# A change to a kernel

A Trainium2 kernel in raw Bass. Each change is traced through the code before it is run; then its result is given, and at the end why.

## The inputs

The reference program's inputs, by name, type and shape:

~~~text
dense_ctx: float32 [512, 16]
ids: int32 [512, 39]
tbl_0: float32 [125000, 16]
tbl_1: float32 [125000, 16]
tbl_2: float32 [1250, 16]
tbl_3: float32 [1250, 16]
tbl_4: float32 [12500, 16]
tbl_5: float32 [1000, 16]
tbl_6: float32 [1250, 16]
tbl_7: float32 [125000, 16]
tbl_8: float32 [1000, 16]
tbl_9: float32 [1000, 16]
tbl_10: float32 [1000, 16]
tbl_11: float32 [1250, 16]
tbl_12: float32 [1250, 16]
tbl_13: float32 [1250, 16]
tbl_14: float32 [1250, 16]
tbl_15: float32 [1250, 16]
tbl_16: float32 [12500, 16]
tbl_17: float32 [1000, 16]
tbl_18: float32 [12500, 16]
tbl_19: float32 [1000, 16]
tbl_20: float32 [1250, 16]
tbl_21: float32 [125000, 16]
tbl_22: float32 [125000, 16]
tbl_23: float32 [125000, 16]
tbl_24: float32 [1250, 16]
tbl_25: float32 [125000, 16]
tbl_26: float32 [125000, 16]
tbl_27: float32 [1000, 16]
tbl_28: float32 [125000, 16]
tbl_29: float32 [12500, 16]
tbl_30: float32 [12500, 16]
tbl_31: float32 [1000, 16]
tbl_32: float32 [1250, 16]
tbl_33: float32 [12500, 16]
tbl_34: float32 [12500, 16]
tbl_35: float32 [125000, 16]
tbl_36: float32 [1250, 16]
tbl_37: float32 [125000, 16]
tbl_38: float32 [1250, 16]
W_top1: float32 [400, 512]
b_top1: float32 [512]
W_top2: float32 [512, 256]
b_top2: float32 [256]
W_top3: float32 [256, 1]
L0_rec_W0: float32 [128, 1521]
L0_rec_b0: float32 [128]
L0_rec_W1: float32 [128, 4992]
L0_rec_b1: float32 [128]
L0_rec_W2: float32 [128, 4992]
L0_rec_b2: float32 [128]
~~~

## The kernel

This version passes the check below. Parts that the changes do not touch are left out, as marked.

~~~python
from contextlib import ExitStack
import concourse.bass as bass
from concourse import mybir
F32 = mybir.dt.float32
F32R = mybir.dt.float32r
I32 = mybir.dt.int32
ALU = mybir.AluOpType
ACT = mybir.ActivationFunctionType
AX = mybir.AxisListType
P = 128
BATCH, FIELDS, DIM, HID = 512, 39, 16, 128
CTX = 16
TOP1, TOP2 = 512, 256
TILE_B = P // DIM
TILES = 4
GROUP_B = TILE_B * TILES
GROUP_N = P * TILES
GROUPS = BATCH // GROUP_B
NT = GROUPS * TILES
QUARTERS = P // GROUP_B
PER_Q = -(-FIELDS // QUARTERS)
SHORT_Q = FIELDS - PER_Q * (QUARTERS - 1)
COLS = QUARTERS * PER_Q
REPS, CHUNKS = 3, 7
ROWS = REPS * FIELDS
LAST_ROWS = 2 * FIELDS
HALF = (FIELDS - 1) // 2
BANK_F = 4
BANKS = -(-FIELDS // BANK_F)
LAST_F = FIELDS - BANK_F * (BANKS - 1)
GRAM = FIELDS + 1
ACT_BANKS = (1, 2, 4, 5, 7, 8, 9)
DVE_BANKS = (0, 3, 6)
N_ACT, N_DVE = len(ACT_BANKS), len(DVE_BANKS)
ACT_RING, DVE_RING = 4, 2
RING = ACT_RING + DVE_RING
N_ACC = 2
BEGINS = DVE_BANKS[0:N_ACC]
PARTS = N_ACC * BANK_F + 1
DVE_ORDER = (("sum before", 8), ("scale", 0), ("sum before", 9), ("scale", 3), ("sum", 1), ("sum", 2),
             ("sum", 4), ("fold before", 0), ("scale", 6), ("sum", 5), ("sum", 7), ("sum", 6))
SUM_ORDER = (1, 2, 4, 5, 7, 6, 8, 9)
N_SUM = len(SUM_ORDER)
GRAM_AT = 3
GRAM_COPY_AT = 4
GATHERS_OF_TILE = (2, 4, 4, 0)
LAYER0_SLOTS = ((0, 4), (0, 9), (1, 4), (1, 8), (2, 4), (2, 9), (3, 4))
HIGH_SLOT = (3, 4)
FIRST_LAYER0_SLOTS = ((1, 8), (2, 0), (2, 2), (2, 5), (2, 8), (3, 1), (3, 4))
FIRST_DIMS_SLOT, FIRST_THREE_SLOT = (0, 9), (2, 3)
NEXT_TURN_SLOT, NEXT_COPY_SLOT = (0, 0), (0, 0)
NEXT_DIMS = 3
W2_FIRST = 5
W2_SLOTS = ((4, 6), (4, 9), (5, 6), (5, 9), (6, 9))
W2_PIECES = (0, 5, 10)
LOW_AT = 4
Z0_AT = 6
DIMS_SLOT = (0, 2)
THREE_SLOT = (2, 0)
TURN_SLOT = (2, 6)
COPY_SLOT = (2, 7)
WARM = 24
DIMS_TURN = 7
EARLY = 4
PLAIN = 8
SPLIT_RING = 4
CTX_AT = (0, 32, 64)
CTX_ROWS = CTX_AT[2] + CTX
H1_AT, H2_AT = 0, TOP1 // P
CTX_TURN_SLOT, CTX_COPY_SLOT = (1, 1), (1, 2)
def fields_of(m):
    return BANK_F if m < BANKS - 1 else LAST_F
def tower(nc, dense_ctx, ids, table, bases, W_top1, b_top1, W_top2, b_top2, W_top3,
          W0, b0, W1, b1, W2, b2, out):
    ctx = ExitStack()
    with ctx:
        def sb(name, shape, dt=F32):
            return ctx.enter_context(nc.sbuf_tensor(name, shape, dt))
        def pb(name):
            return ctx.enter_context(nc.psum_tensor(name, [P, 512], F32))
        def sem(name):
            return ctx.enter_context(nc.semaphore(name))
        ident = sb("ident", [P, P])
        mask = sb("mask", [P, TILE_B])
        ids_all = sb("ids_all", [P, GROUPS, PER_Q], I32)
        base = sb("base", [P, PER_Q], I32)
        idx = [sb(f"idx{u}", [P, PER_Q], I32) for u in range(2)]
        emb = [sb(f"emb{u}", [P, PER_Q, DIM]) for u in range(2)]
        embq = [sb(f"embq{u}", [P, DIM, PER_Q]) for u in range(2)]
        embt = sb("embt", [2 * GROUP_B, DIM, COLS])
        x0t = [sb(f"x0t{u}", [P, TILES, COLS]) for u in range(2)]
        x0a = sb("x0a", [P, TILES, COLS])
        x0t3 = sb("x0t3", [P, TILES, ROWS])
        x0r = sb("x0r", [ROWS, GROUP_N])
        late = sb("late", [P, CHUNKS * GROUP_N])
        x1h = [sb(f"x1h{u}", [P, GROUP_N], F32R) for u in range(2)]
        x1l = [sb(f"x1l{u}", [P, GROUP_N], F32R) for u in range(2)]
        w0t = sb("w0t", [ROWS, CHUNKS, HID])
        w1h = sb("w1h", [P, FIELDS * HID], F32R)
        w1l = sb("w1l", [P, FIELDS * HID], F32R)
        w2t = sb("w2t", [P, FIELDS, HID])
        b1c = sb("b1c", [P, HID])
        acc = [sb(f"acc{u}", [P, HID, PARTS]) for u in range(2)]
        x2 = [sb(f"x2_{u}", [P, HID]) for u in range(2)]
        bdiag = [sb(f"bdiag{u}", [P, TILE_B, GRAM]) for u in range(2)]
        spare = [sb(f"spare{i}", [P, BATCH], F32R) for i in range(8)]
        ctx_w = sb("ctx_w", [CTX_ROWS, TOP1], F32R)
        ctx_x = sb("ctx_x", [CTX_ROWS, BATCH], F32R)
        gram = sb("gram", [P, GRAM, BATCH])
        z0raw = sb("z0raw", [P, BATCH])
        b0c = sb("b0c", [P, 1])
        b2c = sb("b2c", [P, 1])
        b0s = sb("b0s", [P, 1])
        b2s = sb("b2s", [P, 1])
        wt3 = sb("wt3", [P, TOP2 // P])
        bt1 = sb("bt1", [P, TOP1 // P])
        bt2 = sb("bt2", [P, TOP2 // P])
        dctx = sb("dctx", [P, BATCH // P, CTX_ROWS])
        yrow = x0r[0:1, :]
        flat = gram[:, :, :].rearrange("p c b -> p (c b)")
        w1raw = flat[:, 0:FIELDS * HID]
        w0raw = flat[:, 10240:10240 + FIELDS * FIELDS]
        w0sym = flat[:, 12288:12288 + CHUNKS * ROWS]
        pairs = late[0:ROWS, :].rearrange("p (c n) -> p c n", c=CHUNKS)
        wt1 = late[:, 0:3 * TOP1].rearrange("p (c n) -> p c n", c=3)
        wt2 = late[:, 3 * TOP1:3 * TOP1 + TOP1 // P * TOP2].rearrange("p (c n) -> p c n", n=TOP2)
        wt1c = late[0:CTX_ROWS, 5 * GROUP_N:6 * GROUP_N]
        wt1h, wt1l = spare[0:3], spare[3:6]
        z1_at, z2_at = (slice(k * BATCH, (k + 1) * BATCH) for k in range(SPLIT_RING - 2, SPLIT_RING))
        zh = [spare[6][:, :], w1h[:, z1_at], w1h[:, z2_at]]
        zl = [spare[7][:, :], w1l[:, z1_at], w1l[:, z2_at]]
        h1 = [gram[:, H1_AT + c, :] for c in range(TOP1 // P)]
        h2 = [gram[:, H2_AT + c, :] for c in range(TOP2 // P)]
        shifted = [flat[:, 13312 + i * TILES * ROWS:13312 + (i + 1) * TILES * ROWS].rearrange("p (t r) -> p t r", t=TILES)
                   for i in range(4)]
        w2h, w2l = w1h, w1l
        gram_h = [b[:, :] for b in x1h] + [w1h[:, i * BATCH:(i + 1) * BATCH] for i in range(SPLIT_RING - 2)]
        gram_l = [b[:, :] for b in x1l] + [w1l[:, i * BATCH:(i + 1) * BATCH] for i in range(SPLIT_RING - 2)]
        x0d = nc.dram_tensor("x0_scratch", [2, 2 * FIELDS, GROUP_N], F32, kind="Internal").ap()
        yb = [pb(f"yb{i}") for i in range(RING)]
        ya, yd = yb[0:ACT_RING], yb[ACT_RING:RING]
        p0 = pb("p0")
        pq = pb("pq")
        ids_in = sem("ids_in")
        ids_rest = sem("ids_rest")
        idx_ready = sem("idx_ready")
        gathered = [sem(f"gathered{u}") for u in range(2)]
        embq_ready = sem("embq_ready")
        embt_in = sem("embt_in")
        w0_in = sem("w0_in")
        w1_in = sem("w1_in")
        w2_in = [sem(f"w2_in{h}") for h in range(len(W2_PIECES) - 1)]
        w2_turned = sem("w2_turned")
        w2_back = sem("w2_back")
        shifted_ready = sem("shifted_ready")
        shifted_turned = sem("shifted_turned")
        small_in = sem("small_in")
        b1_in = sem("b1_in")
        dense_in = sem("dense_in")
        consts = sem("consts")
        w0_sym = sem("w0_sym")
        w_turned = sem("w_turned")
        w_hi = sem("w_hi")
        w_lo = sem("w_lo")
        sp_waited = sem("sp_waited")
# ... lines 166 to 171 left out
        rolled_in = [sem(f"rolled_in{h}") for h in range(2)]
        pairs_ready = sem("pairs_ready")
        l0_done = sem("l0_done")
        x1h_ready = sem("x1h_ready")
        x1l_ready = sem("x1l_ready")
        z0_ready = sem("z0_ready")
        bank_ready = sem("bank_ready")
        act_scaled = sem("act_scaled")
        dve_scaled = sem("dve_scaled")
        summed = sem("summed")
        x2_ready = sem("x2_ready")
        bdiag_ready = sem("bdiag_ready")
        gram_done = sem("gram_done")
        gram_copied = sem("gram_copied")
        w2_high = sem("w2_high")
        w2_low = sem("w2_low")
        gram_high = sem("gram_high")
        gram_low = sem("gram_low")
        gram_used = sem("gram_used")
        z2_done = sem("z2_done")
        late_clear = sem("late_clear")
        dense_split = sem("dense_split")
        ctx_in = sem("ctx_in")
        ctx_turned = sem("ctx_turned")
        ctx_high = sem("ctx_high")
        ctx_low = sem("ctx_low")
        z0_biased = sem("z0_biased")
        z_high = sem("z_high")
        z_low = sem("z_low")
        z2_low = sem("z2_low")
        bias_ready = sem("bias_ready")
        h1_done = sem("h1_done")
        h1_ready = sem("h1_ready")
        h2_done = sem("h2_done")
        h2_ready = sem("h2_ready")
        y_done = sem("y_done")
        y_ready = sem("y_ready")
        y_out = sem("y_out")
        def y_bank(t, m):
            if m in ACT_BANKS:
                return ya[(t * N_ACT + ACT_BANKS.index(m)) % ACT_RING]
            return yd[(t * N_DVE + DVE_BANKS.index(m)) % DVE_RING]
        def sums_by(T, m):
            return T * N_SUM + SUM_ORDER.index(m) + 1
        def at_least(T, n):
            return not isinstance(T, int) or T >= n
        W_BANKS = -(-FIELDS // 4)
        W0_BANKS = -(-CHUNKS // 4)
        TURNS = W0_BANKS + W_BANKS + W2_FIRST
        def w2_columns(b0, b1):
            return slice(4 * b0 * HID, min(4 * b1, FIELDS) * HID)
        def w2_piece(b):
            return sum(b >= cut for cut in W2_PIECES[1:])
        def w2_before(T, m):
            return sum(slot < (T, m) for slot in W2_SLOTS)
        def split_weights(b):
            j = PLAIN + 4 * b
            return j * HID, min(j + 4, FIELDS) * HID
        W2_SPLITS = -(-(FIELDS - PLAIN) // 4)
        w2flat = w2t[:, :, :].rearrange("p j h -> p (j h)")
        def samples(eng, g, u, quarters):
            for h in quarters:
                eng.dma_start(embt[u * GROUP_B:(u + 1) * GROUP_B, :, h * PER_Q:(h + 1) * PER_Q],
                              embq[u][h * GROUP_B:(h + 1) * GROUP_B, :, :]).then_inc(embt_in, 16)
        def columns(eng, dst, u, done, tiles):
            for t in tiles:
                b = u * GROUP_B + t * TILE_B
                eng.dma_start(dst[:, t, :], embt[b:b + TILE_B, :, :]).then_inc(done, 16)
        block = ctx.enter_context(nc.Block())
        @block.sync
        def _(sp):
# ... lines 243 to 252 left out
            def store_fields(g, u):
                sp.wait_ge(x0r_ready, g + 1)
                sp.dma_start(x0d[u, :, :], x0r[0:2 * FIELDS, :]).then_inc(x0d_out, 16)
            def load_rolled(g, u):
                sp.wait_ge(x0d_out, g * 16)
                for h, (c0, c1) in enumerate(((0, EARLY), (EARLY, CHUNKS))):
                    if h == 1 and at_least(g, 1):
                        sp.wait_ge(l0_done, g)
                    for q in range(REPS):
                        n = c1 - c0 - (1 if q == REPS - 1 and c1 == CHUNKS else 0)
                        first = x0d[u, c0 + CHUNKS * q:c0 + CHUNKS * q + FIELDS, :]
                        row = first.ap[0][0]
                        src = bass.AP(first.tensor, first.offset, [[row, FIELDS], [row, n], [1, GROUP_N]])
                        sp.dma_start(pairs[q * FIELDS:(q + 1) * FIELDS, c0:c0 + n, :], src).then_inc(rolled_in[h], 16)
            def early_columns(g, u):
                if at_least(g, 1):
                    sp.wait_ge(x0t3_ready, g)
                    sp.sem_inc(sp_waited, 1)
                sp.wait_ge(embt_in, (g + 1) * (16 * QUARTERS))
                columns(sp, x0a, u, x0a_in, range(TILES))
            def load_w2(h):
                w = w2_columns(W2_PIECES[h], W2_PIECES[h + 1])
                sp.dma_start(w2flat[:, w], W2[:, w]).then_inc(w2_in[h], 16)
            def prepare(g, u):
                sp.wait_ge(embq_ready, g + 1)
                samples(sp, g, u, range(QUARTERS))
                early_columns(g, u)
                if isinstance(g, int) and g == 2:
                    load_w2(1)
                store_fields(g, u)
                load_rolled(g, u)
            def period(g, u, more=2):
                if more > 0:
                    if at_least(g, 1):
                        sp.wait_ge(act_scaled, g * (TILES * N_ACT))
                        sp.sem_inc(sp_waited, 1)
                        sp.wait_ge(dve_scaled, g * (TILES * N_DVE))
                        sp.sem_inc(sp_waited, 1)
                        sp.wait_ge(bdiag_ready, g * TILES)
                    columns(sp, x0t[1 - u], 1 - u, x0t_in[1 - u], range(TILES))
                if more > 1:
                    prepare(g + 2, u)
# ... lines 295 to 312 left out
            period(GROUPS - 2, 0, 1)
            sp.wait_ge(l0_done, GROUPS)
            sp.dma_start(wt1, W_top1[0:3 * P, :].rearrange("(c p) n -> p c n", p=P)).then_inc(dense_in, 16)
            sp.wait_ge(late_clear, 1)
# ... lines 317 to 323 left out
        def _(pool):
            def rows_of(g, u):
                pool.tensor_tensor(idx[u][:, 0:SHORT_Q], ids_all[:, g, 0:SHORT_Q] if isinstance(g, int) else
                                   ids_all[:, bass.ds(g, 1), 0:SHORT_Q].rearrange("p g i -> p (g i)"),
                                   base[:, 0:SHORT_Q], ALU.add).then_inc(idx_ready, 1)
                n = (QUARTERS - 1) * GROUP_B
                pool.tensor_tensor(idx[u][0:n, SHORT_Q:PER_Q], ids_all[0:n, g, SHORT_Q:PER_Q] if isinstance(g, int) else
                                   ids_all[0:n, bass.ds(g, 1), SHORT_Q:PER_Q].rearrange("p g i -> p (g i)"),
                                   base[0:n, SHORT_Q:PER_Q], ALU.add).then_inc(idx_ready, 1)
            def gather(u, i):
                n = P if i < SHORT_Q else (QUARTERS - 1) * GROUP_B
                pool.indirect_dma_start(emb[u][0:n, i, :], None, table[:, :],
                                        bass.IndirectOffsetOnAxis(idx[u][0:n, i:i + 1], 0)).then_inc(gathered[u], 16)
# ... lines 337 to 355 left out
            for u in range(2):
                if u == 1:
                    pool.wait_ge(ids_rest, 16)
                rows_of(u, u)
                pool.wait_ge(idx_ready, 2 * (u + 1))
                for i in range(PER_Q):
                    if u == 1:
                        pool.wait_ge(w_hi, W0_BANKS + W_BANKS - PER_Q + i + 1)
                    gather(u, i)
            pool.wait_ge(embq_ready, 1)
            rows_of(2, 0)
            pool.wait_ge(idx_ready, 2 * 3)
            for i in range(PER_Q):
                if i < CHUNKS:
                    pool.wait_ge(pairs_ready, i + 1)
                gather(0, i)
            def spread(g, t, u):
                T = g * TILES + t
                if t == 0:
                    pool.wait_ge(x0t_in[u], (g + 2 - u) * (8 * TILES))
                if at_least(T, 2):
                    pool.wait_ge(gram_done, T - 1)
                pool.tensor_tensor(bdiag[t % 2][:, :, 0:FIELDS],
                                   mask[:, :, None].to_broadcast([P, TILE_B, FIELDS]),
                                   x0t[u][:, t, None, 0:FIELDS].to_broadcast([P, TILE_B, FIELDS]),
                                   ALU.mult).then_inc(bdiag_ready, 1)
            def pair_chunk(g, c):
                rows = ROWS if c < CHUNKS - 1 else LAST_ROWS
                if c == 0:
                    pool.wait_ge(x0r_ready, g + 1)
                if c in (0, EARLY):
                    pool.wait_ge(rolled_in[c // EARLY], g * (16 * REPS))
                pool.tensor_tensor(pairs[0:rows, c, :], pairs[0:rows, c, :], x0r[0:rows, :],
                                   ALU.mult).then_inc(pairs_ready, 1)
            def period(g, u, after):
                todo = list(range(PER_Q)) if after > 2 else []
                for t in range(TILES):
                    if t == 0 and after > 2:
                        pool.wait_ge(embq_ready, g + 2)
                        rows_of(g + 3, 1 - u)
                        pool.wait_ge(idx_ready, 2 * (g + 4))
                    spread(g, t, u)
                    for i in range(GATHERS_OF_TILE[t]):
                        if todo:
                            gather(1 - u, todo.pop(0))
                    if t == 0 and after > 0:
                        for c in range(EARLY, CHUNKS):
                            pair_chunk(g + 1, c)
                    if t == TILES - 1 and after > 1:
                        for c in range(EARLY):
                            pair_chunk(g + 2, c)
            for c in range(EARLY):
                pair_chunk(1, c)
            period(0, 0, 3)
            with pool.Fori(0, GROUPS // 2 - 2) as it:
                period(it * 2 + 1, 1, 3)
                period(it * 2 + 2, 0, 3)
            period(GROUPS - 3, 1, 2)
            period(GROUPS - 2, 0, 1)
            pool.wait_ge(l0_done, GROUPS)
            pool.memset(wt1c, 0.0).then_inc(late_clear, 1)
            def split_dense(t):
                if t == 0:
                    pool.wait_ge(dense_in, 16 * 5)
                    for c in range(3):
                        pool.tensor_copy(wt1h[c][:, :], wt1[:, c, :]).then_inc(dense_split, 1)
                if t == 1:
                    pool.wait_ge(dense_split, 3)
                    for c in range(3):
                        pool.tensor_tensor(wt1l[c][:, :], wt1[:, c, :], wt1h[c][:, :].bitcast(F32),
                                           ALU.subtract).then_inc(dense_split, 1)
                if t == 2:
                    low = slice(CTX_AT[2], CTX_AT[2] + CTX)
                    pool.wait_ge(late_clear, 1)
                    pool.tensor_copy(ctx_w[:, :], wt1c).then_inc(dense_split, 1)
                    pool.wait_ge(dense_split, 7)
                    pool.tensor_tensor(ctx_w[low, :], wt1c[low, :], ctx_w[low, :].bitcast(F32), ALU.subtract).then_inc(dense_split, 1)
                    pool.wait_ge(dense_split, 8)
            for t in range(TILES):
                spread(GROUPS - 1, t, 1)
                split_dense(t)
            pool.wait_ge(z_high, 1)
            pool.tensor_tensor(zl[0], z0raw[:, :], zh[0].bitcast(F32), ALU.subtract).then_inc(z_low, 1)
            for b in range(W2_SPLITS):
                lo, hi = split_weights(b)
                pool.wait_ge(w2_high, b + 1)
                pool.tensor_tensor(w2l[:, lo:hi], w2flat[:, lo:hi], w2h[:, lo:hi].bitcast(F32),
                                   ALU.subtract).then_inc(w2_low, 1)
            pool.wait_ge(z_high, 2)
            pool.tensor_tensor(zl[1], gram[:, FIELDS, :], zh[1].bitcast(F32), ALU.subtract).then_inc(z_low, 1)
        @block.scalar
        def _(act):
# ... lines 448 to 453 left out
            def copy_weights(n):
                act.wait_ge(w_turned, n + 1)
                if n < W0_BANKS:
                    for i in range(4 * n, min(4 * n + 4, CHUNKS)):
                        rows = ROWS if i < CHUNKS - 1 else LAST_ROWS
                        op = act.activation(w0t[0:rows, i, :], yb[n % RING][0:rows, (i % 4) * HID:(i % 4 + 1) * HID], ACT.Copy)
                    op.then_inc(w_hi, 1)
                else:
                    j = 4 * (n - W0_BANKS)
                    w = min(4, FIELDS - j) * HID
                    act.activation(w1h[:, j * HID:j * HID + w], yb[n % RING][:, 0:w], ACT.Copy).then_inc(w_hi, 1)
            def copy_fields(g):
                act.wait_ge(x0_turned, g + 1)
                if at_least(g, 1):
                    act.wait_ge(pairs_ready, g * CHUNKS)
                act.activation(x0r[:, :], pq[0:ROWS, :], ACT.Copy).then_inc(x0r_ready, 1)
            def dims_outside(g, half_g, u):
                act.wait_ge(gathered[u], (half_g + 1) * (16 * PER_Q))
                if at_least(g, 2):
                    act.wait_ge(embt_in, (g - 1) * (16 * QUARTERS))
                act.activation(embq[u][:, :, :], emb[u][:, :, :].rearrange("p i d -> p d i"),
                               ACT.Copy).then_inc(embq_ready, 1)
            def three_times(g):
                act.wait_ge(x0a_in, (g + 1) * (16 * TILES))
                if at_least(g, 1):
                    act.wait_ge(x0_turned, g)
                act.activation(x0t3[:, :, :].rearrange("p t (r j) -> p t r j", r=REPS),
                               x0a[:, :, None, 0:FIELDS].to_broadcast([P, TILES, REPS, FIELDS]),
                               ACT.Copy).then_inc(x0t3_ready, 1)
            def shift_fields(c):
                reps = REPS if c < CHUNKS - 1 else REPS - 1
                first = x0t3[:, :, c:c + FIELDS]
                rows, tiles, cols = first.ap
                if c == 0:
                    act.wait_ge(x0t3_ready, 1)
                if c >= len(shifted):
                    act.wait_ge(shifted_turned, c - len(shifted) + 1)
                act.activation(shifted[c % len(shifted)][:, :, 0:reps * FIELDS].rearrange("p t (r j) -> p t r j", r=reps),
                               bass.AP(first.tensor, first.offset, [rows, tiles, [CHUNKS, reps], cols]),
                               ACT.Copy).then_inc(shifted_ready, 1)
            def copy_w2(b):
                w = w2_columns(b, b + 1)
                act.wait_ge(w2_turned, b - W2_FIRST + 1)
                act.activation(w2flat[:, w], pq[:, 0:w.stop - w.start], ACT.Copy).then_inc(w2_back, 1)
            def high_part(g, u):
                act.wait_ge(l0_done, g + 1)
                if at_least(g, 2):
                    act.wait_ge(bank_ready, (g - 1) * (TILES * BANKS))
                act.activation(x1h[u][:, :], p0[:, :], ACT.Identity, bias=b0c[:, :]).then_inc(x1h_ready, 1)
            def copy_gram(T):
                act.wait_ge(gram_done, T + 1)
                act.activation(gram[:, :, bass.ds(T * TILE_B, TILE_B)],
                               pq[:, 0:TILE_B * GRAM].rearrange("p (b c) -> p c b", c=GRAM),
                               ACT.Copy).then_inc(gram_copied, 1)
            def scale(g, t, u, m):
                T = g * TILES + t
                if t == 0 and m == ACT_BANKS[0]:
                    act.wait_ge(x0t_in[u], (g + 2 - u) * (8 * TILES))
                act.wait_ge(bank_ready, T * BANKS + m + 1)
                y = y_bank(t, m)
                for i in range(fields_of(m)):
                    j = BANK_F * m + i
                    part = y[:, i * HID:(i + 1) * HID]
                    op = act.activation(part, part, ACT.Copy, scale=x0t[u][:, t, j:j + 1])
                op.then_inc(act_scaled, 1)
            def period(g, half_g, u, more):
                for t in range(TILES):
                    T = g * TILES + t
                    for m in range(BANKS):
                        if m in ACT_BANKS:
                            scale(g, t, u, m)
                        if more > 0 and (t, m) == HIGH_SLOT:
                            high_part(g + 1, 1 - u)
                        first = isinstance(g, int) and g == 0
                        if more > 1 and (t, m) == (FIRST_DIMS_SLOT if first else DIMS_SLOT):
                            dims_outside(g + 2, half_g + 1, u)
                        if first and (t, m) == NEXT_COPY_SLOT:
                            copy_fields(1)
                        if more > 1 and (t, m) == (FIRST_THREE_SLOT if first else THREE_SLOT):
                            three_times(g + 2)
                        for b, (Tb, mb) in enumerate(W2_SLOTS):
                            if isinstance(g, int) and (Tb + (mb + 1) // BANKS, (mb + 1) % BANKS) == (T, m):
                                copy_w2(W2_FIRST + b)
                        if more > 1 and (t, m) == COPY_SLOT:
                            copy_fields(g + 2)
                        if more == 0 and (t, m) == CTX_COPY_SLOT:
                            act.wait_ge(ctx_turned, 1)
                            act.activation(ctx_x[:, :], p0[0:CTX_ROWS, :], ACT.Copy).then_inc(ctx_high, 1)
                        if more == 0 and (t, m) == THREE_SLOT:
                            act.wait_ge(z0_ready, GROUPS)
                            act.activation(z0raw[:, :], z0raw[:, :], ACT.Identity, bias=b0s[:, :]).then_inc(z0_biased, 1)
                        if more == 0 and (t, m) == COPY_SLOT:
                            act.wait_ge(z0_biased, 1)
                            act.activation(zh[0], z0raw[:, :], ACT.Copy).then_inc(z_high, 1)
                        if m == GRAM_COPY_AT and at_least(T, 2):
                            copy_gram(T - 2)
# ... lines 550 to 581 left out
            def w2_high_part(b):
                lo, hi = split_weights(b)
                if b == 0:
                    act.wait_ge(bank_ready, NT * BANKS)
                act.activation(w2h[:, lo:hi], w2flat[:, lo:hi], ACT.Copy).then_inc(w2_high, 1)
            def gram_high_part(i):
                r = i % SPLIT_RING
                if i == 0:
                    act.wait_ge(gram_copied, NT)
                if i >= SPLIT_RING:
                    act.wait_ge(gram_used, i - SPLIT_RING + 1)
                act.activation(gram_h[r], gram[:, PLAIN + i, :], ACT.Copy).then_inc(gram_high, 1)
# ... lines 594 to 603 left out
            act.wait_ge(z2_done, 1)
            act.activation(zh[2], p0[:, :], ACT.Identity, bias=b2s[:, :]).then_inc(z_high, 1)
            for c in range(TOP1 // P):
                act.wait_ge(h1_done, c + 1)
# ... lines 608 to 611 left out
            act.wait_ge(y_done, 1)
            act.activation(yrow, p0[0:1, :], ACT.Copy).then_inc(y_ready, 1)
        @block.vector
        def _(dve):
            dve.wait_ge(w0_in, 16)
            step = FIELDS + 1
            def cut(at, n):
                return w0raw[:, at:at + step * (n - 1) + 1:step]
# ... lines 620 to 628 left out
            def low_weights(n):
                j = 4 * ((n - W0_BANKS) % W_BANKS)
                w = min(4, FIELDS - j) * HID
                dve.wait_ge(w_turned, n + 1)
                if n >= W0_BANKS + W_BANKS:
                    dve.tensor_copy(w2flat[:, j * HID:j * HID + w], yb[n % RING][:, 0:w]).then_inc(w_lo, 1)
                    return
                dve.wait_ge(w_hi, n + 1)
                dve.tensor_tensor(w1l[:, j * HID:j * HID + w], yb[n % RING][:, 0:w],
                                  w1h[:, j * HID:j * HID + w].bitcast(F32), ALU.subtract).then_inc(w_lo, 1)
            def low_part(g, u):
                dve.wait_ge(x1h_ready, g + 1)
                dve.scalar_tensor_tensor(out=x1l[u][:, :], in0=p0[:, :], scalar=b0c[:, :],
                                         in1=x1h[u][:, :].bitcast(F32), op0=ALU.add,
                                         op1=ALU.subtract).then_inc(x1l_ready, 1)
            def sum_dims(g):
                dve.wait_ge(l0_done, g + 1)
                dve.tensor_reduce(z0raw[:, bass.ds(g * GROUP_B, GROUP_B)],
                                  p0[:, :].rearrange("p (b d) -> p b d", d=DIM), AX.X,
                                  ALU.add).then_inc(z0_ready, 1)
            def parts(y, n):
                return y[:, 0:n * HID].rearrange("p (j h) -> p h j", h=HID)
            def scale(g, t, u, m):
                T = g * TILES + t
# ... lines 653 to 656 left out
                if m in BEGINS:
# ... lines 658 to 660 left out
                    dve.tensor_tensor(acc[t % 2][:, :, at:at + BANK_F], parts(y, BANK_F),
                                      x0t[u][:, t, None, BANK_F * m:BANK_F * (m + 1)].to_broadcast([P, HID, BANK_F]),
                                      ALU.mult).then_inc(dve_scaled, 1)
                    return
                y = y[:, :].rearrange("p (j h) -> p j h", h=HID)
                dve.tensor_tensor(y, y, x0t[u][:, t, BANK_F * m:BANK_F * (m + 1), None].to_broadcast([P, BANK_F, HID]),
                                  ALU.mult).then_inc(dve_scaled, 1)
            def add_bank(T, t, m):
                n = fields_of(m)
# ... lines 670 to 674 left out
                if m in ACT_BANKS:
                    dve.wait_ge(act_scaled, T * N_ACT + ACT_BANKS.index(m) + 1)
                else:
                    dve.wait_ge(dve_scaled, T * N_DVE + DVE_BANKS.index(m) + 1)
                at = BANK_F * (k % N_ACC)
                part = acc[t % 2][:, :, at:at + n]
                dve.tensor_tensor(part, part, parts(y_bank(t, m), n), ALU.add).then_inc(summed, 1)
            def fold(T, t):
                dve.wait_ge(summed, (T + 1) * N_SUM)
                if at_least(T, 2):
                    dve.wait_ge(gram_done, T - 1)
                dve.tensor_reduce(x2[t % 2][:, :], acc[t % 2][:, :, :], AX.X, ALU.add).then_inc(x2_ready, 1)
            def period(g, u, more):
                for t in range(TILES):
                    T = g * TILES + t
                    for kind, m in DVE_ORDER:
                        if kind == "scale":
                            scale(g, t, u, m)
                        elif kind == "sum":
                            add_bank(T, t, m)
                        elif at_least(T, 1):
                            if kind == "sum before":
                                add_bank(T - 1, (t + TILES - 1) % TILES, m)
                            else:
                                fold(T - 1, (t + TILES - 1) % TILES)
                        if more and t == TILES - 1 and (kind, m) == ("sum", LOW_AT):
                            low_part(g + 1, 1 - u)
                        if more and t == TILES - 1 and (kind, m) == ("sum", Z0_AT):
                            sum_dims(g + 1)
                        if not more and t == 1 and (kind, m) == ("sum", LOW_AT):
                            low = slice(CTX_AT[1], CTX_AT[1] + CTX)
                            dve.wait_ge(ctx_high, 1)
                            dve.tensor_tensor(ctx_x[low, :], p0[low, :], ctx_x[low, :].bitcast(F32),
                                              ALU.subtract).then_inc(ctx_low, 1)
            for n in range(W0_BANKS, TURNS):
                low_weights(n)
            dve.wait_ge(x0r_ready, 1)
            for c in range(CHUNKS):
                rows = ROWS if c < CHUNKS - 1 else LAST_ROWS
                dve.wait_ge(shifted_turned, c + 1)
                dve.tensor_tensor(pairs[0:rows, c, :], yb[(TURNS + c) % RING][0:rows, :], x0r[0:rows, :],
                                  ALU.mult).then_inc(pairs_ready, 1)
            low_part(0, 0)
            sum_dims(0)
# ... lines 719 to 724 left out
            period(GROUPS - 2, 0, True)
            period(GROUPS - 1, 1, False)
            for kind, m in DVE_ORDER:
                if kind == "sum before":
                    add_bank(NT - 1, TILES - 1, m)
            fold(NT - 1, TILES - 1)
            for i in range(FIELDS - PLAIN):
# ... lines 732 to 735 left out
                dve.tensor_tensor(gram_l[r], gram[:, PLAIN + i, :], gram_h[r].bitcast(F32),
                                  ALU.subtract).then_inc(gram_low, 1)
            dve.wait_ge(z_high, 3)
            dve.scalar_tensor_tensor(out=zl[2], in0=p0[:, :], scalar=b2s[:, :], in1=zh[2].bitcast(F32),
                                     op0=ALU.add, op1=ALU.subtract).then_inc(z2_low, 1)
        @block.tensor
        def _(pe):
            pe.wait_ge(consts, 9)
            pe.wait_ge(w0_sym, 2 * HALF + 1)
            def wait_bank(n):
                if n < W0_BANKS + RING:
                    if n >= RING:
                        pe.wait_ge(w_hi, n - RING + 1)
                else:
                    pe.wait_ge(w_lo, n - RING - W0_BANKS + 1)
            def turn_weights(n):
                if n >= RING:
                    wait_bank(n)
                if n == W0_BANKS:
                    pe.wait_ge(w1_in, 16)
                if n == W0_BANKS + W_BANKS:
                    pe.wait_ge(w2_in[0], 16)
                if n < W0_BANKS:
                    for i in range(4 * n, min(4 * n + 4, CHUNKS)):
                        rows = ROWS if i < CHUNKS - 1 else LAST_ROWS
                        op = pe.transpose(yb[n % RING][0:rows, (i % 4) * HID:(i % 4 + 1) * HID],
                                          w0sym[:, i * ROWS:i * ROWS + rows], ident[:, :])
                else:
                    raw = w1raw if n < W0_BANKS + W_BANKS else w2flat
                    j0 = 4 * ((n - W0_BANKS) % W_BANKS)
                    for j in range(j0, min(j0 + 4, FIELDS)):
                        op = pe.transpose(yb[n % RING][:, (j - j0) * HID:(j - j0 + 1) * HID],
                                          raw[:, j * HID:(j + 1) * HID], ident[:, :])
                op.then_inc(w_turned, 1)
            def turn_fields(g):
                pe.wait_ge(x0t3_ready, g + 1)
                if at_least(g, 1):
                    pe.wait_ge(x0r_ready, g)
                if at_least(g, 2):
                    pe.wait_ge(gram_copied, (g - 1) * TILES - 3)
                if isinstance(g, int) and g in (2, 3) and w2_before((g - 2) * TILES + TURN_SLOT[0], TURN_SLOT[1]):
                    pe.wait_ge(w2_back, w2_before((g - 2) * TILES + TURN_SLOT[0], TURN_SLOT[1]))
                for t in range(TILES):
                    op = pe.transpose(pq[0:ROWS, t * P:(t + 1) * P], x0t3[:, t, :], ident[:, :])
                op.then_inc(x0_turned, 1)
            def turn_shifted(c):
                rows = ROWS if c < CHUNKS - 1 else LAST_ROWS
                y = yb[(TURNS + c) % RING]
                pe.wait_ge(shifted_ready, c + 1)
                if c < RING:
                    pe.wait_ge(w_lo, TURNS + c - RING - W0_BANKS + 1)
                else:
                    pe.wait_ge(pairs_ready, c - RING + 1)
                for t in range(TILES):
                    op = pe.transpose(y[0:rows, t * P:(t + 1) * P], shifted[c % len(shifted)][:, t, 0:rows], ident[:, :])
                op.then_inc(shifted_turned, 1)
            def turn_w2(T, m, b):
                pe.wait_ge(w2_in[w2_piece(b)], 16)
                pe.wait_ge(gram_copied, T - 1 if m >= GRAM_AT else T - 2)
                pe.wait_ge(x0r_ready, 2 + sum((k, TURN_SLOT) < (T // TILES, (T % TILES, m)) for k in range(2)))
                if b > W2_FIRST:
                    pe.wait_ge(w2_back, b - W2_FIRST)
                for j in range(4 * b, min(4 * b + 4, FIELDS)):
                    op = pe.transpose(pq[:, (j % 4) * HID:(j % 4 + 1) * HID], w2t[:, j, :], ident[:, :])
                op.then_inc(w2_turned, 1)
            def layer0(g, c):
                if c == 0 and at_least(g, 1):
                    pe.wait_ge(x1h_ready, g)
                    pe.wait_ge(x1l_ready, g)
                    pe.wait_ge(z0_ready, g)
                rows = ROWS if c < CHUNKS - 1 else LAST_ROWS
                pe.wait_ge(pairs_ready, g * CHUNKS + c + 1)
                op = pe.matmul(p0[:, :], w0t[0:rows, c, :], pairs[0:rows, c, :],
                               start=(c == 0), stop=(c == CHUNKS - 1))
                if c == CHUNKS - 1:
                    op.then_inc(l0_done, 1)
            def gram_product(T, p, turned):
                pe.wait_ge(x2_ready, T + 1)
                pe.wait_ge(bdiag_ready, T + 1)
                if at_least(T, 1):
                    pe.wait_ge(gram_copied, T)
                pe.wait_ge(x0r_ready, turned)
                pe.matmul(pq[:, 0:TILE_B * GRAM], x2[p][:, :], bdiag[p][:, :, :].rearrange("p b c -> p (b c)"),
                          start=True, stop=True).then_inc(gram_done, 1)
            def bank_free(T, m):
                if m in BEGINS:
                    pe.wait_ge(dve_scaled, T * N_DVE + BEGINS.index(m) + 1)
                else:
                    pe.wait_ge(summed, sums_by(T, m))
            def layer1_bank(g, t, u, m, low=None):
                T = g * TILES + t
                of, ring = (ACT_BANKS, ACT_RING) if m in ACT_BANKS else (DVE_BANKS, DVE_RING)
                k = of.index(m)
                if k >= ring:
                    bank_free(T, of[k - ring])
                elif at_least(T, 1):
                    bank_free(T - 1, of[k - ring])
                y = y_bank(t, m)
                w = fields_of(m) * HID
                at = BANK_F * m * HID
                cols = slice(t * P, (t + 1) * P)
                hi, lo = x1h[u][:, cols], x1l[u][:, cols]
                pe.matmul(y[:, 0:w], hi, w1h[:, at:at + w], start=True, stop=False)
                pe.matmul(y[:, 0:w], hi, w1l[:, at:at + w], start=False, stop=False)
                if low is not None:
                    pe.wait_ge(x1l_ready, low)
                pe.matmul(y[:, 0:w], lo, w1h[:, at:at + w], start=False,
                          stop=True).then_inc(bank_ready, 1)
            def period(g, u, more):
                pe.wait_ge(x1h_ready, g + 1)
                for t in range(TILES):
                    T = g * TILES + t
                    for m in range(BANKS):
                        layer1_bank(g, t, u, m, g + 1 if (t, m) == (0, 0) else None)
                        if m == GRAM_AT and isinstance(T, int) and T < 2 * TILES and w2_before(T, m):
                            pe.wait_ge(w2_back, w2_before(T, m))
                        if m == GRAM_AT and at_least(T, 2):
                            gram_product(T - 2, t % 2, GROUPS if more < 2 else g + 2 if t < 3 else g + 3)
                        if (t, m) == TURN_SLOT and more > 1:
                            turn_fields(g + 2)
                        if (t, m) == CTX_TURN_SLOT and more == 0:
                            pe.wait_ge(ctx_in, 16 * 3)
                            pe.wait_ge(z0_ready, GROUPS)
                            for c in range(BATCH // P):
                                op = pe.transpose(p0[0:CTX_ROWS, c * P:(c + 1) * P], dctx[:, c, :], ident[:, :])
                            op.then_inc(ctx_turned, 1)
                        first = isinstance(g, int) and g == 0
                        if first and (t, m) == NEXT_TURN_SLOT:
                            turn_fields(1)
                        slots = FIRST_LAYER0_SLOTS if first else LAYER0_SLOTS
                        if (t, m) in slots and more > 0:
                            layer0(g + 1, slots.index((t, m)))
                        if isinstance(g, int) and (T, m) in W2_SLOTS:
                            turn_w2(T, m, W2_FIRST + W2_SLOTS.index((T, m)))
            for n in range(TURNS):
                turn_weights(n)
            for i in range(WARM):
                pe.transpose(p0[:, 0:P], ident[:, :], ident[:, :])
            pe.wait_ge(w_hi, W0_BANKS)
            turn_fields(0)
            turn_shifted(0)
            turn_shifted(1)
            for c in range(CHUNKS):
                layer0(0, c)
                if c + 2 < CHUNKS:
                    turn_shifted(c + 2)
            pe.wait_ge(w_hi, W0_BANKS + W_BANKS)
            pe.wait_ge(w_lo, TURNS - W0_BANKS)
            period(0, 0, 2)
            period(1, 1, 2)
            with pe.Fori(1, GROUPS // 2 - 1) as it:
                period(it * 2, 0, 2)
                period(it * 2 + 1, 1, 2)
            period(GROUPS - 2, 0, 1)
            period(GROUPS - 1, 1, 0)
            gram_product(NT - 2, 0, GROUPS)
            def layer2_plain(h):
                cols = slice(h * BATCH // 2, (h + 1) * BATCH // 2)
                for j in range(PLAIN):
                    pe.matmul(p0[:, cols], w2t[:, j, :], gram[:, j, cols], start=(h == 0 and j == 0), stop=False)
            pe.wait_ge(ctx_low, 1)
            pe.wait_ge(gram_copied, NT // 2)
            layer2_plain(0)
            gram_product(NT - 1, 1, GROUPS)
            pe.wait_ge(gram_copied, NT)
            layer2_plain(1)
            for i in range(FIELDS - PLAIN):
                r, j = i % SPLIT_RING, PLAIN + i
                w = slice(j * HID, (j + 1) * HID)
                pe.wait_ge(w2_high, i // 4 + 1)
                pe.wait_ge(gram_high, i + 1)
                pe.matmul(p0[:, :], w2h[:, w], gram_h[r], start=False, stop=False)
                pe.wait_ge(w2_low, i // 4 + 1)
                pe.matmul(p0[:, :], w2l[:, w], gram_h[r], start=False, stop=False)
                pe.wait_ge(gram_low, i + 1)
                op = pe.matmul(p0[:, :], w2h[:, w], gram_l[r], start=False, stop=(j == FIELDS - 1))
                op.then_inc(z2_done if j == FIELDS - 1 else gram_used, 1)
            pe.wait_ge(z_high, 2)
            pe.wait_ge(dense_split, 8)
            pe.wait_ge(ctx_low, 1)
            pe.wait_ge(summed, NT * N_SUM)
            for c in range(TOP1 // P):
                cols = slice(c * P, (c + 1) * P)
                for k in range(2):
                    pe.matmul(yb[c][:, :], wt1h[k][:, cols], zh[k], start=(k == 0), stop=False)
                    pe.matmul(yb[c][:, :], wt1l[k][:, cols], zh[k], start=False, stop=False)
                    pe.wait_ge(z_low, k + 1)
                    pe.matmul(yb[c][:, :], wt1h[k][:, cols], zl[k], start=False, stop=False)
                pe.matmul(yb[c][:, :], ctx_w[:, cols], ctx_x[:, :], start=False, stop=False)
            pe.wait_ge(z_high, 3)
            for c in range(TOP1 // P):
                cols = slice(c * P, (c + 1) * P)
                pe.matmul(yb[c][:, :], wt1h[2][:, cols], zh[2], start=False, stop=False)
                pe.matmul(yb[c][:, :], wt1l[2][:, cols], zh[2], start=False, stop=False)
            pe.wait_ge(z2_low, 1)
            pe.wait_ge(dense_in, 16 * 5)
            for c in range(TOP1 // P):
                pe.matmul(yb[c][:, :], wt1h[2][:, c * P:(c + 1) * P], zl[2], start=False,
                          stop=True).then_inc(h1_done, 1)
            for c in range(TOP1 // P):
# ... lines 936 to 941 left out
            for c in range(TOP2 // P):
                pe.wait_ge(h2_ready, c + 1)
                op = pe.matmul(p0[0:1, :], wt3[:, c:c + 1], h2[c], start=(c == 0), stop=(c == TOP2 // P - 1))
            op.then_inc(y_done, 1)
_REST = ["W_top1", "b_top1", "W_top2", "b_top2", "W_top3", "L0_rec_W0", "L0_rec_b0",
         "L0_rec_W1", "L0_rec_b1", "L0_rec_W2", "L0_rec_b2"]
def kernel(**inputs):
# ... lines 949 to 951 left out
    from concourse.bass_utils import run_bass_kernel_spmd as _run
    nc = _bacc.Bacc("TRN2", target_bir_lowering=False, num_devices=1,
                     dynamic_dma_scratch_size=8192)
    arrays, aps = {}, {}
# ... lines 956 to 966 left out
    for name in ["dense_ctx", "ids", "table", "bases"] + _REST:
        a = _np.ascontiguousarray(laid[name] if name in laid else inputs[name])
        arrays[f"in_{name}_dram"] = a
        aps[name] = nc.dram_tensor(f"in_{name}_dram", a.shape, _mybir.dt.from_np(a.dtype),
                                   kind="ExternalInput").ap()
    out = nc.dram_tensor("out_0_dram", (BATCH, 1), _mybir.dt.float32, kind="ExternalOutput").ap()
    tower(nc, aps["dense_ctx"], aps["ids"], aps["table"], aps["bases"], *[aps[n] for n in _REST], out)
    r = _run(nc, [arrays], core_ids=[0])
    return r.results[0]["out_0_dram"]
~~~

## The check

Each version is built for the chip and then run in the instruction-level simulator with its race detector on. The run must end, and the outputs must be finite and agree with the reference within bounds. A version can fail by a data race, a semaphore race, a deadlock, NaN or inf, wrong values, a read of memory that it has not written, or a refusal by the build. The simulator fills memory that was never written with NaN and refuses most reads of bytes that still belong to an earlier tile.

## Change 1, to the kernel above

~~~diff
--- before.py
+++ after.py
@@ -62,6 +62,8 @@
 WARM = 24
 DIMS_TURN = 7
 EARLY = 4
+HALVED = (4, 5, 6)
+HALF_RING = 3
 PLAIN = 8
 SPLIT_RING = 4
 CTX_AT = (0, 32, 64)
@@ -127,6 +129,8 @@
         wt1c = late[0:CTX_ROWS, 5 * GROUP_N:6 * GROUP_N]
         wt1h, wt1l = spare[0:3], spare[3:6]
         z1_at, z2_at = (slice(k * BATCH, (k + 1) * BATCH) for k in range(SPLIT_RING - 2, SPLIT_RING))
+        pair_h, pair_l = spare[0:HALF_RING], spare[HALF_RING:2 * HALF_RING]
+        w0h, w0l = (spare[i][0:ROWS, 0:len(HALVED) * HID] for i in (6, 7))
         zh = [spare[6][:, :], w1h[:, z1_at], w1h[:, z2_at]]
         zl = [spare[7][:, :], w1l[:, z1_at], w1l[:, z2_at]]
         h1 = [gram[:, H1_AT + c, :] for c in range(TOP1 // P)]
@@ -200,6 +204,10 @@
         z_low = sem("z_low")
         z2_low = sem("z2_low")
         bias_ready = sem("bias_ready")
+        w0_split = sem("w0_split")
+        pair_high = sem("pair_high")
+        pair_low = sem("pair_low")
+        half_used = sem("half_used")
         h1_done = sem("h1_done")
         h1_ready = sem("h1_ready")
         h2_done = sem("h2_done")
@@ -385,8 +393,22 @@
                     pool.wait_ge(x0r_ready, g + 1)
                 if c in (0, EARLY):
                     pool.wait_ge(rolled_in[c // EARLY], g * (16 * REPS))
+                if c not in HALVED or not at_least(g, 2):
+                    pool.tensor_tensor(pairs[0:rows, c, :], pairs[0:rows, c, :], x0r[0:rows, :],
+                                       ALU.mult).then_inc(pairs_ready, 1)
+                    return
+                k = HALVED.index(c)
+                r = k % HALF_RING
+                if k >= HALF_RING:
+                    pool.wait_ge(half_used, (g - 2) * (len(HALVED) - HALF_RING) + k - HALF_RING + 1)
+                pool.tensor_tensor(pair_h[r][0:rows, :], pairs[0:rows, c, :], x0r[0:rows, :],
+                                   ALU.mult).then_inc(pair_high, 1)
                 pool.tensor_tensor(pairs[0:rows, c, :], pairs[0:rows, c, :], x0r[0:rows, :],
                                    ALU.mult).then_inc(pairs_ready, 1)
+                pool.wait_ge(pair_high, (g - 2) * len(HALVED) + k + 1)
+                pool.wait_ge(pairs_ready, g * CHUNKS + c + 1)
+                pool.tensor_tensor(pair_l[r][0:rows, :], pairs[0:rows, c, :], pair_h[r][0:rows, :].bitcast(F32),
+                                   ALU.subtract).then_inc(pair_low, 1)
             def period(g, u, after):
                 todo = list(range(PER_Q)) if after > 2 else []
                 for t in range(TILES):
@@ -404,6 +426,13 @@
                     if t == TILES - 1 and after > 1:
                         for c in range(EARLY):
                             pair_chunk(g + 2, c)
+            pool.wait_ge(w_hi, W0_BANKS)
+            for rows, c0, c1 in ((ROWS, HALVED[0], CHUNKS - 1), (LAST_ROWS, CHUNKS - 1, CHUNKS)):
+                of = w0t[0:rows, c0:c1, :].rearrange("p c h -> p (c h)")
+                w = slice((c0 - HALVED[0]) * HID, (c1 - HALVED[0]) * HID)
+                pool.tensor_copy(w0h[0:rows, w], of).then_inc(w0_split, 1)
+                pool.wait_ge(w0_split, 1 if rows == ROWS else 3)
+                pool.tensor_tensor(w0l[0:rows, w], of, w0h[0:rows, w].bitcast(F32), ALU.subtract).then_inc(w0_split, 1)
             for c in range(EARLY):
                 pair_chunk(1, c)
             period(0, 0, 3)
@@ -804,6 +833,19 @@
                     pe.wait_ge(x1l_ready, g)
                     pe.wait_ge(z0_ready, g)
                 rows = ROWS if c < CHUNKS - 1 else LAST_ROWS
+                if c in HALVED and at_least(g, 2):
+                    k = HALVED.index(c)
+                    r = k % HALF_RING
+                    w = slice(k * HID, (k + 1) * HID)
+                    pe.wait_ge(pair_low, (g - 2) * len(HALVED) + k + 1)
+                    pe.matmul(p0[:, :], w0h[0:rows, w], pair_h[r][0:rows, :], start=False, stop=False)
+                    pe.matmul(p0[:, :], w0l[0:rows, w], pair_h[r][0:rows, :], start=False, stop=False)
+                    op = pe.matmul(p0[:, :], w0h[0:rows, w], pair_l[r][0:rows, :], start=False, stop=(c == CHUNKS - 1))
+                    if c == CHUNKS - 1:
+                        op.then_inc(l0_done, 1)
+                    elif k < len(HALVED) - HALF_RING:
+                        op.then_inc(half_used, 1)
+                    return
                 pe.wait_ge(pairs_ready, g * CHUNKS + c + 1)
                 op = pe.matmul(p0[:, :], w0t[0:rows, c, :], pairs[0:rows, c, :],
                                start=(c == 0), stop=(c == CHUNKS - 1))
@@ -882,6 +924,7 @@
             pe.wait_ge(w_hi, W0_BANKS + W_BANKS)
             pe.wait_ge(w_lo, TURNS - W0_BANKS)
             period(0, 0, 2)
+            pe.wait_ge(w0_split, 4)
             period(1, 1, 2)
             with pe.Fori(1, GROUPS // 2 - 1) as it:
                 period(it * 2, 0, 2)
~~~

### Trace

1. The hunks in order.
   - Constants: `HALVED = (4, 5, 6)`, `HALF_RING = 3`.
   - Views: `pair_h = spare[0:3]`, `pair_l = spare[3:6]`; `w0h`, `w0l` are rows 0:117, columns 0:384 of `spare[6]`, `spare[7]`.
   - Four semaphores: `w0_split`, `pair_high`, `pair_low`, `half_used`.
   - `pair_chunk`: for c in 4..6 and g >= 2, a rounded product, the old in-place product, and a difference.
   - Pool preamble: splits `w0t` chunks 4..6 into `w0h`, `w0l`.
   - `layer0`: for the same c and g, three F32R matmuls into `p0` replace the FP32 one.
   - PE: `pe.wait_ge(w0_split, 4)` between `period(0, 0, 2)` and `period(1, 1, 2)`.

2. Shapes. GROUP_B = 32, GROUP_N = 512, GROUPS = 16, ROWS = 117, LAST_ROWS = 78, W0_BANKS = 2. `spare[i]` is [128, 512] F32R, so `pair_h[r][0:rows, :]` is 117 or 78 by 512, matching `x0r[0:rows, :]` and `p0[:, :]`. `w0h` needs 3 * 128 = 384 columns, and 384 fits in 512. No SBUF is added.

3. Weight split. First trip: rows 117, c0 = 4, c1 = 6, `w` = 0:256, and `of` is 256 wide. The copy makes `w0_split` 1, the wait asks 1, and the subtract makes 2. Second trip: rows 78, c0 = 6, c1 = 7, `w` = 256:384. The copy makes 3, the wait asks 3, and the subtract makes 4. Could 3 be reached without the second copy? Only three increments exist up to that point, so it cannot. `w0t` is written by ACT in `copy_weights` for n = 0, 1, and `pool.wait_ge(w_hi, W0_BANKS)` asks for both. Chunk 6 of `w0t` has only 78 rows written, and only 78 are read. PE reads `w0h[0:rows, w]` with k = 2 as 256:384 of 78 rows, so every byte read was written.

4. First use of the split weights. On PE, `layer0(1, c)` runs in period 0 with `at_least(1, 2)` false, so it takes the old path. `layer0(2, 4)` runs in period 1 at slot (2, 4), after the `w0_split` wait. Can that wait block for ever? Pool reaches the split before `pair_chunk(1, 0)`, and PE in period 0 already waits `pairs_ready` from that chunk. Before the split, Pool waits `pairs_ready` up to 7 (DVE, group 0) and the gather waits, none of which needs period 1. It closes.

5. The two sides must agree on which groups are halved. Pool: `period(0, 0, 3)` calls `pair_chunk(1, 4..6)` with integer g = 1, the old path. The loop calls `pair_chunk(it * 2 + 2, c)` and `pair_chunk(it * 2 + 3, c)`, symbolic, so `at_least` is true; at it = 0 the values are 2 and 3. The tail gives integers 14 and 15. PE: `layer0` gets integers 1, 2, then symbolic 3..14, then 15. Group 1 is plain on both sides; groups 2..15 are halved on both.

6. Counts. Group 2, c = 4: `pair_high` becomes 1 and the wait is (2-2)*3+0+1 = 1. `pairs_ready` stands at 14 after groups 0 and 1, chunks 0..3 of group 2 make 18, and this chunk makes 19; the wait is 2*7+4+1 = 19. Is the order of chunks right? Pool does 4..6 of g+1 at t = 0 and 0..3 of g+2 at t = 3, so the sequence is group order. Middle trip, g = 8, c = 5: `pair_high` wait 6*3+1+1 = 20, `pairs_ready` wait 62. Last, g = 15, c = 6: `pair_high` wait 42, `pairs_ready` 112 = 16*7. PE waits `pair_low` 42 there. One `pairs_ready` increment per chunk remains, so ACT's `pairs_ready, g * CHUNKS` in `copy_fields` still counts correctly.

7. The ring has three slots for three chunks, so both `half_used` branches (`k >= HALF_RING`, `k < len(HALVED) - HALF_RING`, that is k < 0) are never taken. What then keeps `pair_chunk(g, 4)` from overwriting `pair_h[0]` while PE still reads it for group g-1? At c = 4 Pool waits `rolled_in[1]` at g*48. SP issues that group's three DMAs only after `sp.wait_ge(l0_done, g)`, and `l0_done` = g means the last matmul of `layer0(g-1, 6)` finished. The Trainium skill's TensorE page says matmuls complete in program order, so the earlier reads of `pair_h`, `pair_l` are done too. The wait covers c = 5 and 6, which follow on the same queue. The missing counter is replaced by this chain.

8. The new read of `pairs` by the subtract: could the rolled load of the next group overwrite it? That load waits for `l0_done`. `layer0(g, 6)` waits `pair_low` at (g-2)*3+3, which needs all three subtracts. It closes. The read of `x0r` by the first product is followed in Pool's queue by the in-place product whose `pairs_ready` ACT waits for; each core finishes its share of the first before the second, and the second completes only when all cores have.

9. Within Pool, the subtract reads `pair_h` and `pairs` after waits on both producers. The in-place product writes `pairs[c]` directly after the first product read it, without a wait. Is this a hazard? The Trainium skill's GPSIMD page says core k serves partitions 16k..16k+15 of every instruction and starts N+1 after its share of N. Both instructions use the same rows, so the same core reads first and writes second. The documented danger is reading what a different core wrote, which does not occur.

10. Legality and arithmetic. Pool operands are all SBUF. The outputs are F32R written by `tensor_copy` and `tensor_tensor`, and `wt1h`, `wt1l` are built by those same instruction forms. Each matmul has both operands F32R, K = 117 or 78, M = 128, N = 512: one bank. Chunk 0 opens the group in FP32 with `start=True`; the F32R matmuls use `start=False` into the same columns, so they accumulate on set bits. The terms hi·hi, lo·hi and hi·lo leave out only lo·lo. `stop` falls on the last matmul of c = 6, which carries `l0_done`.

11. Later tenants of `spare`. `wt1h`, `wt1l` are written by Pool after `pool.wait_ge(l0_done, GROUPS)`, so after all pair reads. `zh[0]` = `spare[6]` is written by ACT after `z0_biased`, from `z0_ready` 16, from DVE's `l0_done` 16: PE has finished with `w0h`, and Pool's reads of it precede the `w0_split` 4 that PE awaited. `zl[0]` = `spare[7]` is written by Pool after `z_high` 1, on the same chain. No printed line uses `spare` earlier; the left-out lines are not judged.

12. New waits and cycles. PE at (2, 4) of period g waits for `pair_low` of group g+1, produced by Pool at t = 0 of period g after `spread(g, 0)`, which needs `gram_done` from the preceding tiles and `rolled_in[1]` from `l0_done` of group g, reached in period g-1. Pool's added waits are on its own earlier instructions, but for `pool.wait_ge(w_hi, W0_BANKS)` on ACT's copies, and Pool already waits for higher `w_hi` counts in its preamble. No cycle appears.

13. Weighing. The riskiest new access is the reuse of `pair_h` and `pair_l` in each group with no direct counter; `sp.wait_ge(l0_done, g)` before the loads counted by `rolled_in[1]` closes it. The remaining doubt is the unwaited write after read on Pool in step 9 and the unseen lines. The forecast is a pass.

Verdict before the run: it passes the check (chance of passing: 84 in 100).

### Result

The version passed the check.

## Why change 1 passed

A near version read memory that it had not written, or went out of bounds:

~~~text
RuntimeError: Attempt to read data for sbuf tensor w0t (id: 27) accessed memory that's partially uninitialized
~~~

From that version to this one:

~~~diff
--- before.py
+++ after.py
@@ -63,5 +63,5 @@
 DIMS_TURN = 7
 EARLY = 4
-HALVED = (3, 4, 5, 6)
+HALVED = (4, 5, 6)
 HALF_RING = 3
 PLAIN = 8
@@ -427,9 +427,11 @@
                         for c in range(EARLY):
                             pair_chunk(g + 2, c)
-            halved = w0t[:, HALVED[0]:HALVED[-1] + 1, :].rearrange("p c h -> p (c h)")
             pool.wait_ge(w_hi, W0_BANKS)
-            pool.tensor_copy(w0h, halved).then_inc(w0_split, 1)
-            pool.wait_ge(w0_split, 1)
-            pool.tensor_tensor(w0l, halved, w0h.bitcast(F32), ALU.subtract).then_inc(w0_split, 1)
+            for rows, c0, c1 in ((ROWS, HALVED[0], CHUNKS - 1), (LAST_ROWS, CHUNKS - 1, CHUNKS)):
+                of = w0t[0:rows, c0:c1, :].rearrange("p c h -> p (c h)")
+                w = slice((c0 - HALVED[0]) * HID, (c1 - HALVED[0]) * HID)
+                pool.tensor_copy(w0h[0:rows, w], of).then_inc(w0_split, 1)
+                pool.wait_ge(w0_split, 1 if rows == ROWS else 3)
+                pool.tensor_tensor(w0l[0:rows, w], of, w0h[0:rows, w].bitcast(F32), ALU.subtract).then_inc(w0_split, 1)
             for c in range(EARLY):
                 pair_chunk(1, c)
@@ -923,5 +925,5 @@
             pe.wait_ge(w_lo, TURNS - W0_BANKS)
             period(0, 0, 2)
-            pe.wait_ge(w0_split, 2)
+            pe.wait_ge(w0_split, 4)
             period(1, 1, 2)
             with pe.Fori(1, GROUPS // 2 - 1) as it:
~~~

The easiest place to break was the split of `w0t` on Pool. ACT's `copy_weights` fills chunk 6 through `rows = ROWS if i < CHUNKS - 1 else LAST_ROWS`, so only 78 of its 117 rows are ever written. The rule comes from the message and the check: a copy whose read covers unwritten SBUF bytes is refused.

The near version read `w0t[:, HALVED[0]:HALVED[-1] + 1, :]` in one copy, all 117 rows of chunks 3 to 6. Rows 78 to 116 of chunk 6 were unwritten, which fits "memory that's partially uninitialized" on `w0t`. The message names the tensor but not the instruction; `tensor_copy(w0h, halved)` is the likely reader, being first.

Here the loop `((ROWS, HALVED[0], CHUNKS - 1), (LAST_ROWS, CHUNKS - 1, CHUNKS))` reads 117 rows of chunks 4 and 5, then 78 rows of chunk 6. That gives four increments, so `pe.wait_ge(w0_split, 4)` covers both halves, and the PE reads `w0h[0:rows, w]` with 78 rows at c = 6.

Reuse of `pair_h` holds through code: `rolled_in[1]` at 48g follows `sp.wait_ge(l0_done, g)`. Dropping chunk 3 also lets `HALF_RING` cover every halved chunk.

On a chip. No chip run of this version is shown, and a pass in the simulator leaves that open.

The trace in hindsight. The forecast was right. Step 3 decided it: chunk 6 of `w0t` has 78 written rows and only 78 are read, the very point the near version missed. Step 7 correctly replaced the idle `half_used` counter with the `l0_done` chain. The recounts agree: group 2 waits 1 and 19, g = 8 waits 20 and 62, the last waits are 42 and 112. Step 9's doubt about the unwaited write after read is settled for the simulator's race detector by the pass, for these two instructions. Step 11 left the unseen lines about `spare` unjudged, and the pass in the simulator settles that for the checker.

To carry over. When a change adds a whole-tensor read of a buffer whose last chunk is written with fewer rows, compare the rows of each read with the rows its writer fills, and recount the semaphore total if the read is split.
